# A change to a kernel

A Trainium2 kernel in raw Bass. Each change is traced through the code before it is run; then its result is given, and at the end why.

## The inputs

The reference program's inputs, by name, type and shape:

~~~text
x: float32 [4, 256, 256]
ctx_2048: float32 [4, 256, 256]
L0_xattn_Wq: float32 [256, 256]
L0_xattn_bq: float32 [256]
L0_xattn_Wk: float32 [256, 256]
L0_xattn_bk: float32 [256]
L0_xattn_Wv: float32 [256, 256]
L0_xattn_bv: float32 [256]
L0_xattn_Wo: float32 [256, 256]
L0_xattn_bo: float32 [256]
L0_ffn_G: float32 [256, 8]
L0_ffn_gate_w: float32 [8, 32, 256]
L0_ffn_up_w: float32 [8, 32, 256]
L0_ffn_down_w: float32 [8, 256, 32]
L0_ffn_lora_A: float32 [8, 16, 256]
L0_ffn_lora_B: float32 [8, 256, 16]
~~~

## The kernel

This version passes the check below. Parts that the changes do not touch are left out, as marked.

~~~python
from contextlib import ExitStack
import concourse.bass as bass
from concourse import mybir
F32 = mybir.dt.float32
F32R = mybir.dt.float32r
ALU = mybir.AluOpType
ACT = mybir.ActivationFunctionType
AX = mybir.AxisListType
P = 128
B, S, T, D = 4, 256, 256, 256
HEADS = 16
HD = D // HEADS
PAIRS = HEADS // 2
E, F, R = 8, 32, 16
EF, ER = E * F, E * R
KT = D // P
ST = S // P
TT = T // P
QUAD = 32
GROUPS = HEADS // 4
BLK = S // QUAD
EPS = 1e-5
SCALE = HD ** -0.5
NSTACK = 3
NPROB = 8
NWORK = 3
ROWS = 3 * QUAD
MROW = ROWS + HEADS
WORK_STAGES = {"xT", "k", "q", "v", "mrow", "o", "x2T", "logits", "gate", "lora", "up", "wsel",
               "wsel2", "down"}
PHASE = {
    "prep": (0, 5, 32, 58),
    "max": (17, 31, 57, 84),
    "attn": (29, 55, 82, 108),
    "post": (51, 78, 104, 122),
}
PACE = {"max": (0.6, 1.3, 1.3, 1.2), "attn": (1.3, 1.4, 1.3, 0.8)}
OFFSET = {
    "prep": {"ctx": 0, "ln1": 0.1, "k": 1, "norm1": 3, "xT": 4, "q": 6.5, "v": 8.5, "kload": 5, "qload": 11},
    "post": {"o": 2.5, "ln2": 2.6, "norm2": 8, "x2T": 9, "logits": 11.5, "gate": 12, "lora": 14, "up": 15,
             "exps": 14, "route1": 15, "route2": 16.5, "route3": 18, "route4": 19.5, "wsel": 20, "wsel2": 21.5, "down": 24},
}
LATER = {
    "vector": {"xT": 1.3, "x2T": 1.3, "k": 2, "q": 2, "v": 1.5, "pv": 1.3, "o": 2, "ln2": 2.2, "gate": 2, "up": 1.5,
               "logits": 1, "wsel": 1, "wsel2": 0.8, "down": 2},
    "scalar": {"xT": 0.5, "x2T": 0.5, "k": 1, "q": 1},
    "sync": {"k": 2.5, "q": 2.5, "kload": 0, "qload": 0, "mrow": 0.1, "down": 4},
}
def plan(engine=None):
    at = []
    for b in range(B):
        for phase, stages in OFFSET.items():
            at += [(PHASE[phase][b] + t - 8 * (name == "ctx" and b > 1), name, b, 0) for name, t in stages.items()]
        first, pace = PHASE["max"][b], PACE["max"][b]
        at += [(first + pace * h, "max", b, h) for h in range(HEADS)]
        at += [(first + pace * HEADS + 0.5, "mrow", b, 0)]
        first, pace = PHASE["attn"][b], PACE["attn"][b]
        at += [(first + pace * h, "attn", b, h) for h in range(HEADS)]
        at += [(first + pace * (4 * g + 4) + 0.5, "pv", b, g) for g in range(GROUPS)]
    later = LATER.get(engine, {})
    return [x[1:] for x in sorted(at, key=lambda x: x[0] + later.get(x[1], 0))]
def xattn_moe_kernel(nc, x, ctxT, wattn, wffn, woT, wdown, loraB, bq, bk, bv, bo, out):
    ORDER = plan()
    WORK, used = {}, 0
    for name, b, _ in ORDER:
        if name in WORK_STAGES:
            WORK[name, b] = (used % NWORK, used // NWORK)
            used += 1
    with ExitStack() as ctx:
        def sb(name, shape, dt=F32):
            return ctx.enter_context(nc.sbuf_tensor(name, shape, dt))
        def sem(name):
            return ctx.enter_context(nc.semaphore(name))
        s_bank = [ctx.enter_context(nc.psum_tensor(f"s_bank{i}", [P, ST, T], F32)) for i in range(2)]
        t_bank = [ctx.enter_context(nc.psum_tensor(f"t_bank{i}", [P, TT, S], F32)) for i in range(2)]
        u_bank = ctx.enter_context(nc.psum_tensor("u_bank", [P, 2, S], F32))
        work = [ctx.enter_context(nc.psum_tensor(f"work{i}", [P, 2, S], F32)) for i in range(NWORK)]
        WA, WF = 3 * D, 2 * EF + ER + QUAD
        wa_hi, wa_lo = sb("wa_hi", [P, KT, WA], F32R), sb("wa_lo", [P, KT, WA], F32R)
# ... lines 80 to 84 left out
        bv_sb, bo_sb = sb("bv_sb", [P, D]), sb("bo_sb", [P, D])
# ... lines 86 to 89 left out
        mhalf = sb("mhalf", [P, ST])
        xs = sb("xs", [P, B, ST, D])
        xo = sb("xo", [P, 2, ST, D])
        cT = sb("cT", [P, 2, KT, T])
        cT_hi, cT_lo = sb("cT_hi", [P, 2, KT, T], F32R), sb("cT_lo", [P, 2, KT, T], F32R)
        stats = sb("stats", [P, 2, B, ST, 6])
        mv = sb("mv", [P, 2, B, ST, 2])
        vare = sb("vare", [P, 2, B, ST])
        rstd = sb("rstd", [P, 2, B, ST])
        nbias = sb("nbias", [P, 2, B, ST])
        xn = sb("xn", [P, 2, ST, D])
        xT_hi, xT_lo = sb("xT_hi", [P, 2, KT, S], F32R), sb("xT_lo", [P, 2, KT, S], F32R)
        k_hi, k_lo = sb("k_hi", [P, KT, T], F32R), sb("k_lo", [P, KT, T], F32R)
        q_hi, q_lo = sb("q_hi", [P, KT, S], F32R), sb("q_lo", [P, KT, S], F32R)
        vaug = sb("vaug", [P, 3, TT, HEADS, QUAD])
        kstack = [sb(f"kstack{i}", [P, HEADS, T], F32R) for i in range(NSTACK)]
# ... lines 106 to 109 left out
        wa = flat_probs[:, 0:KT * WA].rearrange("p (k o) -> p k o", k=KT)
# ... lines 111 to 115 left out
        x2 = sb("x2", [P, 2, ST, D])
# ... lines 117 to 126 left out
        res = sb("res", [P, 2, ST, D])
        k_parts = nc.dram_tensor("k_parts", [2, 2, D, T], F32, kind="Internal").ap()
        q_parts = nc.dram_tensor("q_parts", [2, 2, D, S], F32, kind="Internal").ap()
        x_in = [sem(f"x_in{b}") for b in range(B)]
        c_in = [sem(f"c_in{b}") for b in range(B)]
        wk_in, wq_in, wv_in, wf_in = sem("wk_in"), sem("wq_in"), sem("wv_in"), sem("wf_in")
        bias_in, wo_in, wd_in = sem("bias_in"), sem("wo_in"), sem("wd_in")
        consts = sem("consts")
        kzero, khalf = sem("kzero"), sem("khalf")
        vones = sem("vones")
        wa_hi_ready, wa_lo_ready = sem("wa_hi_ready"), sem("wa_lo_ready")
        wf_ready = sem("wf_ready")
        work_ready = [sem(f"work_ready{i}") for i in range(NWORK)]
        work_free = [sem(f"work_free{i}") for i in range(NWORK)]
        moments = sem("moments")
        rstd_ready = sem("rstd_ready")
        xn_ready = sem("xn_ready")
# ... lines 144 to 146 left out
        c_ready = sem("c_ready")
        khi_ready, qhi_ready = sem("khi_ready"), sem("qhi_ready")
# ... lines 149 to 156 left out
        xo_ready = sem("xo_ready")
# ... lines 158 to 161 left out
        LN = {}
        for name, b, _ in ORDER:
            if name in ("ln1", "ln2"):
                LN[int(name == "ln2"), b] = len(LN)
        block = ctx.enter_context(nc.Block())
        @block.sync
        def _(sp):
            wview = wattn.rearrange("(k p) o -> p k o", p=P)
            sp.dma_start(wa[:, :, 0:D], wview[:, :, 0:D]).then_inc(wk_in, 16)
            sp.dma_start(xs[:, 0], x[0].rearrange("(t p) d -> p t d", p=P)).then_inc(x_in[0], 16)
            sp.dma_start(wa[:, :, D:2 * D], wview[:, :, D:2 * D]).then_inc(wq_in, 16)
            sp.dma_start(xs[:, 1], x[1].rearrange("(t p) d -> p t d", p=P)).then_inc(x_in[1], 16)
            sp.dma_start(wa[:, :, 2 * D:3 * D], wview[:, :, 2 * D:3 * D]).then_inc(wv_in, 16)
            def later_loads():
                sp.dma_start(wo[:], woT).then_inc(wo_in, 16)
                sp.dma_start(wf[:, :, 0:2 * EF + ER + E], wffn.rearrange("(k p) o -> p k o", p=P)).then_inc(wf_in, 16)
                for b in range(2, B):
                    sp.dma_start(xs[:, b], x[b].rearrange("(t p) d -> p t d", p=P)).then_inc(x_in[b], 16)
                sp.dma_start(wd[:], wdown.rearrange("(k p) o -> p k o", p=P)).then_inc(wd_in, 16)
                sp.dma_start(lb[:], loraB).then_inc(wd_in, 16)
            for name, b, _ in plan("sync"):
                if name == "ctx" and b >= 2:
                    sp.wait_ge(c_ready, b - 1)
                    sp.dma_start(cT[:, b % 2], ctxT[b].rearrange("(k p) t -> p k t", p=P)).then_inc(c_in[b], 16)
                if name == "k":
                    sp.wait_ge(khi_ready, b + 1)
                    sp.dma_start(k_parts[b % 2, 0].rearrange("(k p) t -> p k t", p=P), k_hi[:].bitcast(F32)).then_inc(k_stored, 16)
                    bank, turn = WORK["k", b]
                    sp.wait_ge(work_free[bank], turn + 1)
                    sp.dma_start(k_parts[b % 2, 1].rearrange("(k p) t -> p k t", p=P), k_lo[:].bitcast(F32)).then_inc(k_stored, 16)
                if name == "kload":
                    sp.wait_ge(k_stored, 32 * (b + 1))
                    if b < NSTACK:
                        sp.wait_ge(kzero, b + 1)
                    else:
                        sp.wait_ge(t_ready, HEADS * (b - NSTACK + 1))
                    for g, part in enumerate((0, 0, 1)):
                        for half in range(2):
                            src = k_parts[b % 2, part].rearrange("(p h d) t -> h d p t", h=2, d=HD)[half]
                            lo = QUAD * g + HD * half
                            dst = kstack[b % NSTACK][lo:lo + HD].bitcast(F32).rearrange("d (p h) t -> d h p t", h=2)[:, half]
                            sp.dma_start(dst, src).then_inc(k_stacked[b % NSTACK], 16)
                if name == "q":
                    sp.wait_ge(qhi_ready, b + 1)
                    sp.dma_start(q_parts[b % 2, 0].rearrange("(k p) t -> p k t", p=P), q_hi[:].bitcast(F32)).then_inc(q_stored, 16)
                    bank, turn = WORK["q", b]
                    sp.wait_ge(work_free[bank], turn + 1)
                    sp.dma_start(q_parts[b % 2, 1].rearrange("(k p) t -> p k t", p=P), q_lo[:].bitcast(F32)).then_inc(q_stored, 16)
                if name == "qload":
                    sp.wait_ge(q_stored, 32 * (b + 1))
                    if b >= NSTACK:
                        sp.wait_ge(t_ready, HEADS * (b - NSTACK + 1))
                    for g, part in enumerate((0, 1, 0)):
                        sp.dma_start(qstack[b % NSTACK][QUAD * g:QUAD * (g + 1)].bitcast(F32),
                                     q_parts[b % 2, part].rearrange("(p r) s -> r p s", r=QUAD))\
                            .then_inc(q_stacked[b % NSTACK], 16)
                    if b == 0:
                        later_loads()
# ... lines 220 to 232 left out
        def _(pool):
            chain = [0]
            def link(ins):
                chain[0] += 1
                ins.then_inc(pool_chain, 1)
                pool.wait_ge(pool_chain, chain[0])
            pool.memset(mhalf[:], -0.5).then_inc(consts, 1)
            link(pool.memset(ident[:], 0.0))
            pool.affine_select(out=ident[:], in_=ident[:], compare_op=ALU.not_equal, fill=1.0, base=0,
                               pattern=[[-1, P]], channel_multiplier=1).then_inc(consts, 1)
            pool.wait_ge(consts, 2)
            def context_parts(b):
                pool.wait_ge(c_in[b], 16)
                bank, turn = WORK["v", b - 2]
                pool.wait_ge(work_ready[bank], turn + 1)
                link(pool.tensor_scalar(cT_hi[:, b % 2], cT[:, b % 2], 1.0, None, ALU.mult))
                pool.tensor_tensor(cT_lo[:, b % 2], cT[:, b % 2], cT_hi[:, b % 2].bitcast(F32), ALU.subtract)\
                    .then_inc(c_ready, 1)
            def stack_constants(i):
                z = kstack[i][:].bitcast(F32)
                if i == 0:
                    z = z[:, HEADS // 2:]
                link(pool.memset(z, 0.0))
                if i == 0:
                    pool.wait_ge(khalf, 1)
                rows = kstack[i][ROWS:MROW]
                pool.affine_select(out=rows, in_=rows, compare_op=ALU.not_equal, fill=-1.0, base=0,
                                   pattern=[[-1, HEADS], [0, T]], channel_multiplier=1).then_inc(kzero, 1)
                pool.wait_ge(kzero, i + 1)
            def other_constants():
                link(pool.memset(sel_f[:, 0:2], 0.5))
                link(pool.memset(sel_f[:, 2], 1.0))
                for k, width in ((0, F), (1, F), (2, R)):
                    first = -width * (P // F) * k if k < 2 else 0
                    link(pool.affine_select(out=sel_f[:, k], in_=sel_f[:, k], compare_op=ALU.is_ge, fill=0.0,
                                            base=-first, pattern=[[1, P]], channel_multiplier=-width))
                    link(pool.affine_select(out=sel_f[:, k], in_=sel_f[:, k], compare_op=ALU.is_ge, fill=0.0,
                                            base=width - 1 + first, pattern=[[-1, P]], channel_multiplier=width))
                link(pool.tensor_scalar(sel[:], sel_f[:], 1.0, None, ALU.mult))
                link(pool.memset(wpad[:], 0.0))
                for e in range(E):
                    last = pool.memset(pref[:, :, e], float(E - e))
                link(last)
                link(pool.memset(wf[:, :, WF - QUAD + E:WF], 0.0))
                pool.wait_ge(wf_in, 16)
                link(pool.tensor_scalar(wf_hi[:], wf, 1.0, None, ALU.mult))
                pool.tensor_tensor(wf_lo[:], wf, wf_hi[:].bitcast(F32), ALU.subtract).then_inc(wf_ready, 1)
            stack_constants(0)
            for name, b, i in plan("gpsimd"):
                if name in ("ln1", "ln2"):
                    w = int(name == "ln2")
                    n = LN[w, b]
                    pool.wait_ge(moments, n + 1)
                    link(pool.tensor_scalar(vare[:, w, b], mv[:, w, b, :, 1], EPS, None, ALU.add))
                    ins = pool.tensor_tensor(rstd[:, w, b], vare[:, w, b], mhalf[:], ALU.pow)
                    link(ins)
                    ins = pool.tensor_tensor(nbias[:, w, b], mv[:, w, b, :, 0], rstd[:, w, b], ALU.mult)
                    link(ins)
                    pool.tensor_scalar(nbias[:, w, b], nbias[:, w, b], -1.0, None, ALU.mult).then_inc(rstd_ready, 1)
                if name == "ctx" and b >= 2:
                    context_parts(b)
                if name == "ln1" and b == 1:
                    for n in range(3):
                        pool.memset(vaug[:, n, :, :, HD:QUAD], 1.0).then_inc(vones, 1)
                    stack_constants(1)
                    other_constants()
                    stack_constants(2)
                if name == "mrow":
                    pool.wait_ge(bias_in, 64)
                    if b >= 2:
                        pool.wait_ge(moments, LN[1, b - 2] + 1)
                    for t in range(ST):
                        pool.tensor_tensor(xo[:, b % 2, t], xs[:, b, t], bo_sb[:], ALU.add).then_inc(xo_ready, 1)
        @block.scalar
        def _(act):
            act.dma_start(cT[:, 0], ctxT[0].rearrange("(k p) t -> p k t", p=P)).then_inc(c_in[0], 16)
            act.dma_start(bk_sb[:], bk).then_inc(bias_in, 16)
            act.dma_start(bq_sb[:], bq).then_inc(bias_in, 16)
            act.dma_start(bv_sb[:], bv.partition_broadcast(P)).then_inc(bias_in, 16)
            act.dma_start(bo_sb[:], bo.partition_broadcast(P)).then_inc(bias_in, 16)
            act.dma_start(cT[:, 1], ctxT[1].rearrange("(k p) t -> p k t", p=P)).then_inc(c_in[1], 16)
            for w_in, n in ((wk_in, 0), (wq_in, 1), (wv_in, 2)):
                act.wait_ge(w_in, 16)
                act.copy(wa_hi[:, :, n * D:(n + 1) * D], wa[:, :, n * D:(n + 1) * D]).then_inc(wa_hi_ready, 1)
            for name, b, i in plan("scalar"):
                if (name, b) in WORK:
                    bank, turn = WORK[name, b]
                if name in ("norm1", "norm2"):
                    w = int(name == "norm2")
                    src = x2[:, b % 2] if w else xs[:, b]
                    act.wait_ge(rstd_ready, LN[w, b] + 1)
                    if b:
                        tb, tt = WORK["x2T" if w else "xT", b - 1]
                        act.wait_ge(work_ready[tb], tt + 1)
                    for t in range(ST):
                        ins = act.activation(xn[:, w, t], src[:, t], ACT.Identity, bias=nbias[:, w, b, t:t + 1],
                                             scale=rstd[:, w, b, t:t + 1])
                    ins.then_inc(xn_ready, 1)
                if name in ("xT", "x2T"):
                    n = LN[int(name == "x2T"), b]
                    act.wait_ge(work_ready[bank], turn + 1)
                    act.copy(xT_hi[:, int(name == "x2T")], work[bank][:]).then_inc(hi_ready, 1)
                if name in ("k", "q"):
                    dst, bias, done, kept = (k_hi, bk_sb, khi_ready, k_stored) if name == "k" else (q_hi, bq_sb, qhi_ready, q_stored)
                    act.wait_ge(work_ready[bank], turn + 1)
                    act.wait_ge(bias_in, 64)
                    if b:
                        act.wait_ge(kept, 32 * b)
                    for o in range(KT):
                        ins = act.activation(dst[:, o], work[bank][:, o], ACT.Identity, bias=bias[:, o:o + 1])
                    ins.then_inc(done, 1)
                if name == "mrow":
                    act.wait_ge(work_ready[bank], turn + 1)
                    act.copy(qstack[b % NSTACK][ROWS:MROW, 0:2], work[bank][0:HEADS, 0:1].to_broadcast([HEADS, 2, S])).then_inc(work_free[bank], 1)
                if name == "attn":
                    n = HEADS * b + i
                    act.wait_ge(t_ready, n + 1)
                    if n == 0:
                        act.wait_ge(wa_lo_ready, 3)
                        act.wait_ge(wf_ready, 1)
                    if n >= NPROB:
                        act.wait_ge(pv_done, (n - NPROB) // 4 + 1)
                    act.activation(probs[:, n % NPROB], t_bank[n % 2][:], ACT.Exp, scale=SCALE).then_inc(exp_done, 1)
                if name == "exps":
                    act.wait_ge(logits_ready, b + 1)
                    act.activation(rt[:, 1], rt[:, 0], ACT.Exp).then_inc(e_ready, 1)
                if name == "gate":
                    act.wait_ge(work_ready[bank], turn + 1)
                    act.activation(th[:], work[bank][:], ACT.Tanh, scale=0.5).then_inc(th_ready, 1)
                if name == "lora":
                    act.wait_ge(work_ready[bank], turn + 1)
                    act.copy(lr[:], work[bank][:, 0]).then_inc(work_free[bank], 1)
        @block.vector
        def _(dve):
            chain = [0]
            def link(ins):
                chain[0] += 1
                ins.then_inc(dve_chain, 1)
                dve.wait_ge(dve_chain, chain[0])
            dve.memset(kstack[0][:, 0:HEADS // 2].bitcast(F32), 0.0).then_inc(khalf, 1)
            def moments_of(src, w, b):
                for t in range(ST):
                    ins = dve.bn_stats(stats[:, w, b, t], src[:, t])
                link(ins)
                for t in range(ST):
                    ins = dve.bn_aggr(mv[:, w, b, t], stats[:, w, b, t])
                ins.then_inc(moments, 1)
            def weight_parts(n):
                at = slice(n * D, (n + 1) * D)
                dve.wait_ge(wa_hi_ready, n + 1)
                dve.tensor_tensor(wa_lo[:, :, at], wa[:, :, at], wa_hi[:, :, at].bitcast(F32),
                                  ALU.subtract).then_inc(wa_lo_ready, 1)
            def wide(t):
                return t.unsqueeze(2).to_broadcast([QUAD, BLK, E])
            below, ex, key, pick1, rest, pick2 = (rt[:, n] for n in range(6))
            for name, b, i in plan("vector"):
                if (name, b) in WORK:
                    bank, turn = WORK[name, b]
                if name == "ctx" and b < 2:
                    dve.wait_ge(c_in[b], 16)
                    link(dve.tensor_copy(cT_hi[:, b], cT[:, b]))
                    dve.tensor_tensor(cT_lo[:, b], cT[:, b], cT_hi[:, b].bitcast(F32), ALU.subtract).then_inc(c_ready, 1)
                if name == "ln1":
                    dve.wait_ge(x_in[b], 16)
                    moments_of(xs[:, b], 0, b)
                    if b == 0:
                        weight_parts(0)
                        weight_parts(1)
                    if b == 1:
                        weight_parts(2)
                if name in ("xT", "x2T"):
                    w = int(name == "x2T")
                    dve.wait_ge(hi_ready, LN[w, b] + 1)
                    dve.tensor_tensor(xT_lo[:, w], work[bank][:], xT_hi[:, w].bitcast(F32), ALU.subtract)\
                        .then_inc(work_free[bank], 1)
                if name in ("k", "q"):
                    hi, lo, bias, up, kept = (k_hi, k_lo, bk_sb, khi_ready, k_stored) if name == "k" else \
                        (q_hi, q_lo, bq_sb, qhi_ready, q_stored)
                    dve.wait_ge(up, b + 1)
                    if b:
                        dve.wait_ge(kept, 32 * b)
                    for o in range(KT):
                        ins = dve.scalar_tensor_tensor(out=lo[:, o], in0=work[bank][:, o], scalar=bias[:, o:o + 1],
                                                       in1=hi[:, o].bitcast(F32), op0=ALU.add, op1=ALU.subtract)
                    ins.then_inc(work_free[bank], 1)
                if name == "v":
                    dve.wait_ge(work_ready[bank], turn + 1)
                    dve.wait_ge(bias_in, 64)
                    if b >= 3:
                        dve.wait_ge(pv_done, GROUPS * (b - 2))
                    for t in range(TT):
                        ins = dve.tensor_tensor(vaug[:, b % 3, t, :, 0:HD],
                                                work[bank][:, t].rearrange("p (h d) -> p h d", d=HD),
                                                bv_sb[:].rearrange("p (h d) -> p h d", d=HD), ALU.add)
# ... lines 427 to 431 left out
                if name == "pv":
# ... lines 433 to 439 left out
                    if i % 2:
                        dve.wait_ge(u_read, n + 1)
                        if b and i == 1:
                            ob, ot = WORK["o", b - 1]
                            dve.wait_ge(work_ready[ob], ot + 1)
                        dve.transpose(attnT[:, i // 2], un[:, i // 2]).then_inc(attn_ready, 1)
                if name == "o":
                    dve.wait_ge(work_ready[bank], turn + 1)
                    dve.wait_ge(xo_ready, ST * (b + 1))
                    ins = dve.tensor_tensor(x2[:, b % 2], work[bank][:], xo[:, b % 2], ALU.add)
                    ins.then_inc(work_free[bank], 1)
# ... lines 451 to 454 left out
                if name == "logits":
                    dve.wait_ge(work_ready[bank], turn + 1)
                    dve.transpose(logT[:], work[bank][0:QUAD, 0]).then_inc(work_free[bank], 1)
                    dve.wait_ge(work_free[bank], turn + 1)
                    logit = logT[:, :, 0:E]
                    link(dve.tensor_reduce(r1[:, 0], logit, AX.X, ALU.max))
                    dve.tensor_tensor(below, logit, wide(r1[:, 0]), ALU.subtract).then_inc(logits_ready, 1)
                    dve.wait_ge(logits_ready, b + 1)
                    link(dve.scalar_tensor_tensor(out=key, in0=below, scalar=0.0, in1=pref[:], op0=ALU.is_equal,
# ... lines 464 to 514 left out
        def _(pe):
            def product(dst, left, right, terms=((0, 0), (0, 1), (1, 0))):
                steps = [(k, i, j) for i, j in terms for k in range(KT)]
                for n, (k, i, j) in enumerate(steps):
                    ins = pe.matmul(dst, left(i, k), right(j, k), start=(n == 0), stop=(n == len(steps) - 1))
                return ins
            wap, wfp, cp = (wa_hi, wa_lo), (wf_hi, wf_lo), (cT_hi, cT_lo)
            xp = (xT_hi, xT_lo)
            for name, b, i in plan("tensor"):
# ... lines 524 to 528 left out
                if name in ("xT", "x2T"):
                    w = int(name == "x2T")
                    if LN[w, b] == 0:
                        pe.wait_ge(consts, 2)
                    pe.wait_ge(xn_ready, LN[w, b] + 1)
                    for k in range(KT):
                        for t in range(ST):
                            ins = pe.transpose(dst[:, k, t * P:(t + 1) * P], xn[:, w, t, k * P:(k + 1) * P], ident[:])
                    ins.then_inc(work_ready[bank], 1)
                if name == "k":
                    pe.wait_ge(wa_lo_ready, 1)
                    pe.wait_ge(c_ready, b + 1)
                    for o in range(KT):
                        ins = product(dst[:, o], lambda i, k: wap[i][:, k, o * P:(o + 1) * P], lambda j, k: cp[j][:, b % 2, k])
                    ins.then_inc(work_ready[bank], 1)
                if name == "q":
                    pe.wait_ge(wa_lo_ready, 2)
                    xb, xt_ = WORK["xT", b]
                    pe.wait_ge(work_free[xb], xt_ + 1)
                    for o in range(KT):
                        ins = product(dst[:, o], lambda i, k: wap[i][:, k, D + o * P:D + (o + 1) * P],
                                      lambda j, k: xp[j][:, 0, k])
                    ins.then_inc(work_ready[bank], 1)
                if name == "v":
                    pe.wait_ge(wa_lo_ready, 3)
                    for t in range(TT):
                        ins = product(dst[:, t], lambda i, k: cp[i][:, b % 2, k, t * P:(t + 1) * P],
                                      lambda j, k: wap[j][:, k, 2 * D:3 * D])
                    ins.then_inc(work_ready[bank], 1)
                if name == "max":
                    n = HEADS * b + i
                    if i == 0:
                        pe.wait_ge(k_stacked[b % NSTACK], 96 * (b // NSTACK + 1))
                        pe.wait_ge(q_stacked[b % NSTACK], 48 * (b // NSTACK + 1))
                    if n >= 2:
                        pe.wait_ge(max_done, n - 1)
# ... lines 565 to 569 left out
                if name == "mrow":
                    pe.wait_ge(max_done, HEADS * (b + 1))
                    for t in range(ST):
                        ins = pe.transpose(dst[0:HEADS, 0, t * P:(t + 1) * P], rowmax[:, b % 2, t], ident[:])
                    ins.then_inc(work_ready[bank], 1)
                if name == "attn":
                    n = HEADS * b + i
                    if n >= 2:
                        pe.wait_ge(exp_done, n - 1)
                    if i == 0:
                        mb, mt = WORK["mrow", b]
                        pe.wait_ge(work_free[mb], mt + 1)
                    elif i == 4:
                        pe.wait_ge(mrow_ready[b], 16)
                    ks, qs = kstack[b % NSTACK], qstack[b % NSTACK]
                    for t in range(TT):
                        ins = pe.matmul(t_bank[n % 2][:, t], ks[0:MROW, i, t * P:(t + 1) * P], qs[0:MROW, i // 2],
                                        start=True, stop=True)
                    ins.then_inc(t_ready, 1)
                if name == "pv":
                    n = GROUPS * b + i
                    pe.wait_ge(exp_done, HEADS * b + 4 * i + 4)
                    if n:
                        pe.wait_ge(u_read, n)
                    if i == 0:
                        vb, vt = WORK["v", b]
                        pe.wait_ge(work_free[vb], vt + 1)
                        pe.wait_ge(vones, 3)
                    for t in range(TT):
                        for j in range(4):
# ... lines 600 to 604 left out
                if name == "o":
                    pe.wait_ge(wo_in, 16)
                    pe.wait_ge(attn_ready, 2 * (b + 1))
                    for t in range(ST):
                        for k in range(2):
                            ins = pe.matmul(dst[:, t], attnT[:, k, t * P:(t + 1) * P], wo[:, k], start=(k == 0),
                                            stop=(k == 1))
                    ins.then_inc(work_ready[bank], 1)
                if name in ("logits", "gate", "up", "lora"):
                    if name == "logits":
                        pe.wait_ge(wf_ready, 1)
                        xb, xt_ = WORK["x2T", b]
                        pe.wait_ge(work_free[xb], xt_ + 1)
                    first, width, tiles = {"gate": (0, P, 2), "up": (EF, P, 2), "lora": (2 * EF, P, 1),
                                           "logits": (2 * EF + ER, QUAD, 1)}[name]
                    for o in range(tiles):
                        at = first + o * P
                        ins = product(dst[0:width, o], lambda i, k: wfp[i][:, k, at:at + width],
                                      lambda j, k: xp[j][:, 1, k])
                    ins.then_inc(work_ready[bank], 1)
                if name in ("wsel", "wsel2"):
                    pe.wait_ge(wT_ready, b + 1)
                    for o, k in enumerate((0, 1) if name == "wsel" else (2,)):
                        for n, part in enumerate((wT_hi, wT_lo)):
                            ins = pe.matmul(dst[:, o], sel[:, k], part[:], start=(n == 0), stop=(n == 1))
                    ins.then_inc(work_ready[bank], 1)
                if name == "down":
                    if b == 0:
                        pe.wait_ge(wd_in, 32)
                    for st in ("wsel", "wsel2"):
                        sb_, s_t = WORK[st, b]
                        pe.wait_ge(work_free[sb_], s_t + 1)
                    for t in range(ST):
# ... lines 638 to 640 left out
                        ins = pe.matmul(dst[:, t], lrw[:, at], lb[:], start=False, stop=True)
                    ins.then_inc(work_ready[bank], 1)
def kernel(**inputs):
    import numpy as np
# ... lines 645 to 663 left out
    for name, v in arrays.items():
        arrays[name] = v = np.ascontiguousarray(v)
        args.append(nc.dram_tensor(name, v.shape, mybir.dt.from_np(v.dtype), kind="ExternalInput").ap())
    args.append(nc.dram_tensor("out", [B, S, D], F32, kind="ExternalOutput").ap())
# ... lines 668 to 671 left out
~~~

## The check

Each version is built for the chip and then run in the instruction-level simulator with its race detector on. The run must end, and the outputs must be finite and agree with the reference within bounds. A version can fail by a data race, a semaphore race, a deadlock, NaN or inf, wrong values, a read of memory that it has not written, or a refusal by the build. The simulator fills memory that was never written with NaN and refuses most reads of bytes that still belong to an earlier tile.

## Change 1, to the kernel above

~~~diff
--- before.py
+++ after.py
@@ -36,7 +36,7 @@
 }
 PACE = {"max": (0.6, 1.3, 1.3, 1.2), "attn": (1.3, 1.4, 1.3, 0.8)}
 OFFSET = {
-    "prep": {"ctx": 0, "ln1": 0.1, "k": 1, "norm1": 3, "xT": 4, "q": 6.5, "v": 8.5, "kload": 5, "qload": 11},
+    "prep": {"ctx": 0.5, "ln1": 0.1, "k": 1, "norm1": 2, "xT": 3, "q": 6, "v": 8.5, "kload": 6, "qload": 7},
     "post": {"o": 2.5, "ln2": 2.6, "norm2": 8, "x2T": 9, "logits": 11.5, "gate": 12, "lora": 14, "up": 15,
              "exps": 14, "route1": 15, "route2": 16.5, "route3": 18, "route4": 19.5, "wsel": 20, "wsel2": 21.5, "down": 24},
 }
@@ -46,11 +46,19 @@
     "scalar": {"xT": 0.5, "x2T": 0.5, "k": 1, "q": 1},
     "sync": {"k": 2.5, "q": 2.5, "kload": 0, "qload": 0, "mrow": 0.1, "down": 4},
 }
+CONSTANTS = {
+    "zeros": (-2, 14, 22), "minus": (3, 17, 25), "ones": (13,), "consts": (18,),
+    "wk": (0.6,), "wq": (3.5,), "wv": (4,),
+}
+OWN = {
+    "prep": {n: (0, 0, -8, -8) if n == "ctx" else (0, 0, 0, 0) for n in OFFSET["prep"]},
+    "post": {n: (0, 0, 0, 0) for n in OFFSET["post"]},
+}
 def plan(engine=None):
-    at = []
+    at = [(t, name, n, 0) for name, places in CONSTANTS.items() for n, t in enumerate(places)]
     for b in range(B):
         for phase, stages in OFFSET.items():
-            at += [(PHASE[phase][b] + t - 8 * (name == "ctx" and b > 1), name, b, 0) for name, t in stages.items()]
+            at += [(PHASE[phase][b] + t + OWN[phase][name][b], name, b, 0) for name, t in stages.items()]
         first, pace = PHASE["max"][b], PACE["max"][b]
         at += [(first + pace * h, "max", b, h) for h in range(HEADS)]
         at += [(first + pace * HEADS + 0.5, "mrow", b, 0)]
@@ -66,6 +74,7 @@
         if name in WORK_STAGES:
             WORK[name, b] = (used % NWORK, used // NWORK)
             used += 1
+    WEIGHTS = {name: (n, slice(n * D, (n + 1) * D)) for n, name in enumerate(("wk", "wq", "wv"))}
     with ExitStack() as ctx:
         def sb(name, shape, dt=F32):
             return ctx.enter_context(nc.sbuf_tensor(name, shape, dt))
@@ -96,7 +105,6 @@
         mv = sb("mv", [P, 2, B, ST, 2])
         vare = sb("vare", [P, 2, B, ST])
         rstd = sb("rstd", [P, 2, B, ST])
-        nbias = sb("nbias", [P, 2, B, ST])
         xn = sb("xn", [P, 2, ST, D])
         xT_hi, xT_lo = sb("xT_hi", [P, 2, KT, S], F32R), sb("xT_lo", [P, 2, KT, S], F32R)
         k_hi, k_lo = sb("k_hi", [P, KT, T], F32R), sb("k_lo", [P, KT, T], F32R)
@@ -130,9 +138,10 @@
         x_in = [sem(f"x_in{b}") for b in range(B)]
         c_in = [sem(f"c_in{b}") for b in range(B)]
         wk_in, wq_in, wv_in, wf_in = sem("wk_in"), sem("wq_in"), sem("wv_in"), sem("wf_in")
-        bias_in, wo_in, wd_in = sem("bias_in"), sem("wo_in"), sem("wd_in")
+        bias_in, value_bias_in = sem("bias_in"), sem("value_bias_in")
+        wo_in, wd_in = sem("wo_in"), sem("wd_in")
         consts = sem("consts")
-        kzero, khalf = sem("kzero"), sem("khalf")
+        kzero, khalf, kminus = sem("kzero"), sem("khalf"), sem("kminus")
         vones = sem("vones")
         wa_hi_ready, wa_lo_ready = sem("wa_hi_ready"), sem("wa_lo_ready")
         wf_ready = sem("wf_ready")
@@ -167,11 +176,14 @@
         @block.sync
         def _(sp):
             wview = wattn.rearrange("(k p) o -> p k o", p=P)
+            sp.dma_start(xs[:, 0], x[0].rearrange("(t p) d -> p t d", p=P)).then_inc(x_in[0], 16)
             sp.dma_start(wa[:, :, 0:D], wview[:, :, 0:D]).then_inc(wk_in, 16)
-            sp.dma_start(xs[:, 0], x[0].rearrange("(t p) d -> p t d", p=P)).then_inc(x_in[0], 16)
             sp.dma_start(wa[:, :, D:2 * D], wview[:, :, D:2 * D]).then_inc(wq_in, 16)
+            sp.dma_start(cT[:, 1], ctxT[1].rearrange("(k p) t -> p k t", p=P)).then_inc(c_in[1], 16)
+            sp.dma_start(wa[:, :, 2 * D:3 * D], wview[:, :, 2 * D:3 * D]).then_inc(wv_in, 16)
             sp.dma_start(xs[:, 1], x[1].rearrange("(t p) d -> p t d", p=P)).then_inc(x_in[1], 16)
-            sp.dma_start(wa[:, :, 2 * D:3 * D], wview[:, :, 2 * D:3 * D]).then_inc(wv_in, 16)
+            sp.dma_start(bv_sb[:], bv.partition_broadcast(P)).then_inc(value_bias_in, 16)
+            sp.dma_start(bo_sb[:], bo.partition_broadcast(P)).then_inc(value_bias_in, 16)
             def later_loads():
                 sp.dma_start(wo[:], woT).then_inc(wo_in, 16)
                 sp.dma_start(wf[:, :, 0:2 * EF + ER + E], wffn.rearrange("(k p) o -> p k o", p=P)).then_inc(wf_in, 16)
@@ -184,13 +196,15 @@
                     sp.wait_ge(c_ready, b - 1)
                     sp.dma_start(cT[:, b % 2], ctxT[b].rearrange("(k p) t -> p k t", p=P)).then_inc(c_in[b], 16)
                 if name == "k":
-                    sp.wait_ge(khi_ready, b + 1)
+                    sp.wait_ge(khi_ready, KT * (b + 1))
                     sp.dma_start(k_parts[b % 2, 0].rearrange("(k p) t -> p k t", p=P), k_hi[:].bitcast(F32)).then_inc(k_stored, 16)
                     bank, turn = WORK["k", b]
                     sp.wait_ge(work_free[bank], turn + 1)
                     sp.dma_start(k_parts[b % 2, 1].rearrange("(k p) t -> p k t", p=P), k_lo[:].bitcast(F32)).then_inc(k_stored, 16)
                 if name == "kload":
                     sp.wait_ge(k_stored, 32 * (b + 1))
+                    if b == 0:
+                        sp.wait_ge(khalf, 1)
                     if b < NSTACK:
                         sp.wait_ge(kzero, b + 1)
                     else:
@@ -202,7 +216,7 @@
                             dst = kstack[b % NSTACK][lo:lo + HD].bitcast(F32).rearrange("d (p h) t -> d h p t", h=2)[:, half]
                             sp.dma_start(dst, src).then_inc(k_stacked[b % NSTACK], 16)
                 if name == "q":
-                    sp.wait_ge(qhi_ready, b + 1)
+                    sp.wait_ge(qhi_ready, KT * (b + 1))
                     sp.dma_start(q_parts[b % 2, 0].rearrange("(k p) t -> p k t", p=P), q_hi[:].bitcast(F32)).then_inc(q_stored, 16)
                     bank, turn = WORK["q", b]
                     sp.wait_ge(work_free[bank], turn + 1)
@@ -248,17 +262,20 @@
                 link(pool.tensor_scalar(cT_hi[:, b % 2], cT[:, b % 2], 1.0, None, ALU.mult))
                 pool.tensor_tensor(cT_lo[:, b % 2], cT[:, b % 2], cT_hi[:, b % 2].bitcast(F32), ALU.subtract)\
                     .then_inc(c_ready, 1)
+                pool.wait_ge(c_ready, b + 1)
             def stack_constants(i):
                 z = kstack[i][:].bitcast(F32)
                 if i == 0:
                     z = z[:, HEADS // 2:]
-                link(pool.memset(z, 0.0))
+                pool.memset(z, 0.0).then_inc(kzero, 1)
+                pool.wait_ge(kzero, i + 1)
+            def own_rows(i):
                 if i == 0:
                     pool.wait_ge(khalf, 1)
                 rows = kstack[i][ROWS:MROW]
                 pool.affine_select(out=rows, in_=rows, compare_op=ALU.not_equal, fill=-1.0, base=0,
-                                   pattern=[[-1, HEADS], [0, T]], channel_multiplier=1).then_inc(kzero, 1)
-                pool.wait_ge(kzero, i + 1)
+                                   pattern=[[-1, HEADS], [0, T]], channel_multiplier=1).then_inc(kminus, 1)
+                pool.wait_ge(kminus, i + 1)
             def other_constants():
                 link(pool.memset(sel_f[:, 0:2], 0.5))
                 link(pool.memset(sel_f[:, 2], 1.0))
@@ -277,57 +294,46 @@
                 pool.wait_ge(wf_in, 16)
                 link(pool.tensor_scalar(wf_hi[:], wf, 1.0, None, ALU.mult))
                 pool.tensor_tensor(wf_lo[:], wf, wf_hi[:].bitcast(F32), ALU.subtract).then_inc(wf_ready, 1)
-            stack_constants(0)
+                pool.wait_ge(wf_ready, 1)
             for name, b, i in plan("gpsimd"):
                 if name in ("ln1", "ln2"):
                     w = int(name == "ln2")
                     n = LN[w, b]
                     pool.wait_ge(moments, n + 1)
                     link(pool.tensor_scalar(vare[:, w, b], mv[:, w, b, :, 1], EPS, None, ALU.add))
-                    ins = pool.tensor_tensor(rstd[:, w, b], vare[:, w, b], mhalf[:], ALU.pow)
-                    link(ins)
-                    ins = pool.tensor_tensor(nbias[:, w, b], mv[:, w, b, :, 0], rstd[:, w, b], ALU.mult)
-                    link(ins)
-                    pool.tensor_scalar(nbias[:, w, b], nbias[:, w, b], -1.0, None, ALU.mult).then_inc(rstd_ready, 1)
+                    pool.tensor_tensor(rstd[:, w, b], vare[:, w, b], mhalf[:], ALU.pow).then_inc(rstd_ready, 1)
+                    pool.wait_ge(rstd_ready, n + 1)
                 if name == "ctx" and b >= 2:
                     context_parts(b)
-                if name == "ln1" and b == 1:
+                if name == "minus":
+                    own_rows(b)
+                if name == "zeros":
+                    stack_constants(b)
+                if name == "ones":
                     for n in range(3):
                         pool.memset(vaug[:, n, :, :, HD:QUAD], 1.0).then_inc(vones, 1)
-                    stack_constants(1)
+                    pool.wait_ge(vones, 3)
+                if name == "consts":
                     other_constants()
-                    stack_constants(2)
                 if name == "mrow":
-                    pool.wait_ge(bias_in, 64)
+                    pool.wait_ge(value_bias_in, 32)
                     if b >= 2:
                         pool.wait_ge(moments, LN[1, b - 2] + 1)
                     for t in range(ST):
                         pool.tensor_tensor(xo[:, b % 2, t], xs[:, b, t], bo_sb[:], ALU.add).then_inc(xo_ready, 1)
+                    pool.wait_ge(xo_ready, ST * (b + 1))
         @block.scalar
         def _(act):
             act.dma_start(cT[:, 0], ctxT[0].rearrange("(k p) t -> p k t", p=P)).then_inc(c_in[0], 16)
             act.dma_start(bk_sb[:], bk).then_inc(bias_in, 16)
             act.dma_start(bq_sb[:], bq).then_inc(bias_in, 16)
-            act.dma_start(bv_sb[:], bv.partition_broadcast(P)).then_inc(bias_in, 16)
-            act.dma_start(bo_sb[:], bo.partition_broadcast(P)).then_inc(bias_in, 16)
-            act.dma_start(cT[:, 1], ctxT[1].rearrange("(k p) t -> p k t", p=P)).then_inc(c_in[1], 16)
-            for w_in, n in ((wk_in, 0), (wq_in, 1), (wv_in, 2)):
-                act.wait_ge(w_in, 16)
-                act.copy(wa_hi[:, :, n * D:(n + 1) * D], wa[:, :, n * D:(n + 1) * D]).then_inc(wa_hi_ready, 1)
             for name, b, i in plan("scalar"):
                 if (name, b) in WORK:
                     bank, turn = WORK[name, b]
-                if name in ("norm1", "norm2"):
-                    w = int(name == "norm2")
-                    src = x2[:, b % 2] if w else xs[:, b]
-                    act.wait_ge(rstd_ready, LN[w, b] + 1)
-                    if b:
-                        tb, tt = WORK["x2T" if w else "xT", b - 1]
-                        act.wait_ge(work_ready[tb], tt + 1)
-                    for t in range(ST):
-                        ins = act.activation(xn[:, w, t], src[:, t], ACT.Identity, bias=nbias[:, w, b, t:t + 1],
-                                             scale=rstd[:, w, b, t:t + 1])
-                    ins.then_inc(xn_ready, 1)
+                if name in WEIGHTS:
+                    n, at = WEIGHTS[name]
+                    act.wait_ge((wk_in, wq_in, wv_in)[n], 16)
+                    act.copy(wa_hi[:, :, at], wa[:, :, at]).then_inc(wa_hi_ready, 1)
                 if name in ("xT", "x2T"):
                     n = LN[int(name == "x2T"), b]
                     act.wait_ge(work_ready[bank], turn + 1)
@@ -335,12 +341,11 @@
                 if name in ("k", "q"):
                     dst, bias, done, kept = (k_hi, bk_sb, khi_ready, k_stored) if name == "k" else (q_hi, bq_sb, qhi_ready, q_stored)
                     act.wait_ge(work_ready[bank], turn + 1)
-                    act.wait_ge(bias_in, 64)
+                    act.wait_ge(bias_in, 32)
                     if b:
                         act.wait_ge(kept, 32 * b)
                     for o in range(KT):
-                        ins = act.activation(dst[:, o], work[bank][:, o], ACT.Identity, bias=bias[:, o:o + 1])
-                    ins.then_inc(done, 1)
+                        act.activation(dst[:, o], work[bank][:, o], ACT.Identity, bias=bias[:, o:o + 1]).then_inc(done, 1)
                 if name == "mrow":
                     act.wait_ge(work_ready[bank], turn + 1)
                     act.copy(qstack[b % NSTACK][ROWS:MROW, 0:2], work[bank][0:HEADS, 0:1].to_broadcast([HEADS, 2, S])).then_inc(work_free[bank], 1)
@@ -377,11 +382,6 @@
                 for t in range(ST):
                     ins = dve.bn_aggr(mv[:, w, b, t], stats[:, w, b, t])
                 ins.then_inc(moments, 1)
-            def weight_parts(n):
-                at = slice(n * D, (n + 1) * D)
-                dve.wait_ge(wa_hi_ready, n + 1)
-                dve.tensor_tensor(wa_lo[:, :, at], wa[:, :, at], wa_hi[:, :, at].bitcast(F32),
-                                  ALU.subtract).then_inc(wa_lo_ready, 1)
             def wide(t):
                 return t.unsqueeze(2).to_broadcast([QUAD, BLK, E])
             below, ex, key, pick1, rest, pick2 = (rt[:, n] for n in range(6))
@@ -395,11 +395,22 @@
                 if name == "ln1":
                     dve.wait_ge(x_in[b], 16)
                     moments_of(xs[:, b], 0, b)
-                    if b == 0:
-                        weight_parts(0)
-                        weight_parts(1)
-                    if b == 1:
-                        weight_parts(2)
+                if name in WEIGHTS:
+                    n, at = WEIGHTS[name]
+                    dve.wait_ge(wa_hi_ready, n + 1)
+                    dve.tensor_tensor(wa_lo[:, :, at], wa[:, :, at], wa_hi[:, :, at].bitcast(F32),
+                                      ALU.subtract).then_inc(wa_lo_ready, 1)
+                if name in ("norm1", "norm2"):
+                    w = int(name == "norm2")
+                    src = x2[:, b % 2] if w else xs[:, b]
+                    dve.wait_ge(rstd_ready, LN[w, b] + 1)
+                    if b:
+                        tb, tt = WORK["x2T" if w else "xT", b - 1]
+                        dve.wait_ge(work_ready[tb], tt + 1)
+                    for t in range(ST):
+                        ins = dve.tensor_scalar(xn[:, w, t], src[:, t], mv[:, w, b, t, 0:1], rstd[:, w, b, t:t + 1],
+                                                ALU.subtract, ALU.mult)
+                    ins.then_inc(xn_ready, 1)
                 if name in ("xT", "x2T"):
                     w = int(name == "x2T")
                     dve.wait_ge(hi_ready, LN[w, b] + 1)
@@ -408,16 +419,16 @@
                 if name in ("k", "q"):
                     hi, lo, bias, up, kept = (k_hi, k_lo, bk_sb, khi_ready, k_stored) if name == "k" else \
                         (q_hi, q_lo, bq_sb, qhi_ready, q_stored)
-                    dve.wait_ge(up, b + 1)
                     if b:
                         dve.wait_ge(kept, 32 * b)
                     for o in range(KT):
+                        dve.wait_ge(up, KT * b + o + 1)
                         ins = dve.scalar_tensor_tensor(out=lo[:, o], in0=work[bank][:, o], scalar=bias[:, o:o + 1],
                                                        in1=hi[:, o].bitcast(F32), op0=ALU.add, op1=ALU.subtract)
                     ins.then_inc(work_free[bank], 1)
                 if name == "v":
                     dve.wait_ge(work_ready[bank], turn + 1)
-                    dve.wait_ge(bias_in, 64)
+                    dve.wait_ge(value_bias_in, 32)
                     if b >= 3:
                         dve.wait_ge(pv_done, GROUPS * (b - 2))
                     for t in range(TT):
@@ -579,6 +590,8 @@
                     if i == 0:
                         mb, mt = WORK["mrow", b]
                         pe.wait_ge(work_free[mb], mt + 1)
+                        if b < NSTACK:
+                            pe.wait_ge(kminus, b + 1)
                     elif i == 4:
                         pe.wait_ge(mrow_ready[b], 16)
                     ks, qs = kstack[b % NSTACK], qstack[b % NSTACK]
~~~

### Trace

1. Inventory, in diff order.
   - `OFFSET["prep"]`: ctx 0→0.5, norm1 3→2, xT 4→3, q 6.5→6, kload 5→6, qload 11→7.
   - New `CONSTANTS` stages and `OWN` table, read by `plan`. `LATER` and `PHASE` appear as unchanged context.
   - `WEIGHTS` maps wk, wq, wv to slices of `wa`.
   - `nbias` dropped. Semaphores `value_bias_in` and `kminus` added.
   - Sync: loads reordered, and cT[:, 1], bv and bo move in from scalar. khi_ready and qhi_ready waits become `KT * (b + 1)`. kload b=0 also waits `khalf`.
   - Pool: kstack zeroing split from rows 96:112 (`own_rows`). rstd chain shortened, extra self-waits added, vaug ones and constants become plan stages.
   - Scalar: weight copies become stages, norm leaves, `bias_in` 64→32, one increment per o in k and q.
   - Vector: weight_parts become stages, norm arrives as tensor_scalar, and k and q wait per o.
   - Tensor: attn i==0 waits `kminus` for b<3.

2. Work banks come from `ORDER`. The first entries are k0 at 1, xT0 at 3, q0 at 6, k1 at 6, xT1 at 8, v0 at 8.5, q1 at 11, v1 at 13.5, mrow0 at 27.1. The sort is stable and b=0 is appended first, so q0 precedes k1. The (bank, turn) pairs are k0 (0,0), xT0 (1,0), q0 (2,0), k1 (0,1), xT1 (1,1), v0 (2,1), q1 (0,2), v1 (1,2), mrow0 (2,2). Do other engines keep the tie? Scalar has q0 and k1 both at 7, vector both at 8, sync both at 8.5, each again with q0 first. That agrees.

3. Vector's early order: ln1_0 0.1, ctx0 0.5, wk 0.6, norm1_0 2, k0 3, wq 3.5, wv 4, xT0 4.3, ln1_1 5.1, ctx1 5.5, norm1_1 7, q0 8, k1 8. Norm1_0 needs rstd_ready 1, which Pool's ln1_0 at 0.1 gives after `moments` 1. k0 needs khi_ready 1, from scalar k0, which needs PE k0. PE k0 needs wa_lo_ready 1 and c_ready 1, both issued earlier on vector. No cycle here.

4. Scalar's early order: wk 0.6, k0 2, wq 3.5 (tied with xT0 at 3.5, constants first), xT0, wv 4, q0 7, k1 7. wq waits only on a load. PE q0 needs wa_lo_ready 2 and work_free[1] ≥ 1, both reached by vector at 3.5 and 4.3. Scalar q0 and vector q0 can therefore complete.

5. Norm on vector: `(src - mean) * rstd` equals the old scale and bias form. mv was written by vector, and the rstd_ready wait follows Pool's wait on `moments`, so bn_aggr had completed. For b=1 the overwrite of xn[:, 0] waits work_ready[1] ≥ 1, so the transposes are done. The two [P,1] scalars are both fp32, and all is in SBUF. The values are sound.

6. kstack: `pool.memset(z, 0.0).then_inc(kzero, 1)` precedes the loads through `kzero`, and for stack 0 vector's half through `khalf`. kload writes rows 0:96 and own_rows writes 96:112, so they are disjoint. attn reads rows 0:112 after `kminus`. The max matmul's row range is in left-out lines, so nothing is claimed on it.

7. Biases: k and q use bk and bq, two loads, 32. v and mrow use `value_bias_in` 32 for bv and bo. Both counts match.

8. Scalar and vector in k/q now overlap. Scalar o=0 increments khi_ready to 1 and goes on to read `work[bank][:, 1]`. Vector passes `dve.wait_ge(up, KT * b + o + 1)` at 1 and reads `work[bank][:, 0]`. The work tensor is 2·256·4 = 2048 bytes, one bank. The Trainium skill (PSUM) says ScalarE and VectorE reading the same bank and quadrant together raise PSUM_COLLISION, reads against reads included. Nothing printed orders those two reads. On the chip this is a hazard. The bytes are disjoint and both accesses read, so a detector that looks for conflicting bytes would have nothing to flag. This stands as a possible fault.

9. Sync order next. Does each load follow its store in the same stream? `LATER["sync"]` adds 2.5 to k and q and 0 to kload and qload. For b=0: k store 1+2.5 = 3.5, kload 6, which is the right way round. q store 6+2.5 = 8.5, qload 0+7 = 7. So qload now comes before the q store. Before the change these were 9 and 11.

10. Follow sync for b=0. After k and kload it reaches qload: `sp.wait_ge(q_stored, 32 * (b + 1))`, a wait for 32. The printed increments of q_stored are the two dma_starts in the same program's `if name == "q"` branch, each 16, with value 0 so far. Those are issued only at position 8.5, after the wait. One sequencer runs its stream in order, so sync never gets past it. Could another engine increment q_stored? In the printed code of scalar, vector, Pool and tensor it appears only as `kept` in waits.

11. Other batches: b=1 has q store 13.5 against qload 12, b=2 40.5 against 39, b=3 66.5 against 65. Each is inverted in the same way, with no earlier surplus to meet the count. Stalled sync also never runs `later_loads()`, so wf_in stays 0 and Pool stops in other_constants. PE max i=0 waits `q_stacked[0]` ≥ 48, which only qload supplies. The outputs are never produced.

12. Weighing. The stall of step 10 needs no timing: every schedule has sync waiting on its own later stores. The shared-bank reads of step 8 happen earlier in time, but count only if two reads are treated as a conflict. The certain fault is the self-wait, so the expected failure is a hang, with a bank conflict report as the lesser possibility.

Verdict before the run: it deadlocks (chance of passing: 2 in 100).

### Result

The version failed with a data race.

~~~text
PsumBankConflict: PSUM bank conflict (core 0): DVE READ(work0) and the earlier Activation READ(work0) both use PSUM bank 5, partitions 0-31, and nothing orders them: the earlier instruction is Activation instruction #6 and engine DVE is only synchronized with Activation instructions through #5.
Prior Instruction I-320 : ACT Activation out=[dt.float32r@k_hi_set+256:[[512, 128], [1, 256]]] in=[dt.float32@work0_set+256:[[512, 128], [1, 256]], dt.float32@bk_sb_set+1:[[2, 128], [1, 1]], 1, 0] func=ActivationFunctionType.Identity  update:S[khi_ready]++1
Current Instruction I-612 : DVE TensorScalarPtr wait:S[khi_ready]>=1 out=[dt.float32r@k_lo_set:[[512, 128], [1, 256]]] in=[dt.float32@work0_set:[[512, 128], [1, 256]], dt.float32@bk_sb_set:[[2, 128], [1, 1]], dt.float32@k_hi_set:[[512, 128], [1, 256]]] op0=AluOpType.add reverse0=False op1=AluOpType.subtract reverse1=False apply_transpose=False is_tensor_scalar_addr=False is_scalar_tensor_tensor=True is_tensor_tensor_scan=False negate_second_output=False 
~~~

## Trying a fix

Step 8 found this fault: Activation I-320 is the `o` = 1 read of work0, DVE I-612 the `o` = 0 read released by `khi_ready` >= 1, both in bank 5. The shared k/q loop needs both Activation reads finished. Steps 9 to 11 add the inverted q store, mended through `LATER`.

~~~diff
--- before.py
+++ after.py
@@ -45,5 +45,5 @@
                "logits": 1, "wsel": 1, "wsel2": 0.8, "down": 2},
     "scalar": {"xT": 0.5, "x2T": 0.5, "k": 1, "q": 1},
-    "sync": {"k": 2.5, "q": 2.5, "kload": 0, "qload": 0, "mrow": 0.1, "down": 4},
+    "sync": {"k": 2.5, "q": 0.5, "kload": 0, "qload": 0, "mrow": 0.1, "down": 4},
 }
 CONSTANTS = {
@@ -422,6 +422,6 @@
                     if b:
                         dve.wait_ge(kept, 32 * b)
+                    dve.wait_ge(up, KT * (b + 1))
                     for o in range(KT):
-                        dve.wait_ge(up, KT * b + o + 1)
                         ins = dve.scalar_tensor_tensor(out=lo[:, o], in0=work[bank][:, o], scalar=bias[:, o:o + 1],
                                                        in1=hi[:, o].bitcast(F32), op0=ALU.add, op1=ALU.subtract)
~~~

Waiting for `KT * (b + 1)` puts both vector reads of k and q behind both scalar reads, and the count is met by the two increments per batch. With 0.5, the q store sits at 6.5, 11.5, 38.5 and 64.5, before qload at 7, 12, 39 and 65, and still after kload, whose inputs do not depend on q. The remaining risk is a fault in the moved norm or in left-out lines, such as the rows that the max matmul reads. Chance of passing: 85 in 100.

The patched version passed the check.

The pass bears out the whole-batch wait and the q store placed before `qload`; neither hunk ran alone, so the pass does not prove either separately, and the patched version was not run on a chip. The patch cures the fault. It gives up the overlap of vector's `o` = 0 read with scalar's `o` = 1 read, and leaves scalar's increment per `o` without a separate reader. `qload` keeps its offset of 7.

## Why change 1 failed

The deciding rule is in the message and in the Trainium skill's PSUM page: accesses by two engines to one bank and quadrant need an order, even when both are reads and the columns are disjoint. Before the change, the only increment came from the last activation of the loop, and vector waited for it before its own loop, so no vector read could start earlier.

The second fault, found in the trace, follows another rule: a wait that only later instructions of the same stream can satisfy never ends.

On a chip the results would be at risk if the reads overlap: the same page reports `PSUM_COLLISION` and mostly wrong data for colliding readers.

The trace in hindsight. Step 8 found the exact pair of accesses and the exact skill rule. It then discounted them with "a detector that looks for conflicting bytes would have nothing to flag". That was assumed: the checker works by bank and counts reads against reads. Step 12 carried the error on by treating the conflict as only possible and the hang as the expected failure. Yet a missing order is found from the semaphores, without a timed overlap. It also comes first: sync stalls at `qload` of b=0, which stands after `kload`, and `kload` waits for the `k_lo` store that vector's k of b=0 releases through `work_free`. Step 4's claim that the q pair "can therefore complete" holds for its waits; q has the same unordered reads, which step 8 covers.

The hang of steps 9 to 11 recounts correctly. The run stopped earlier, so that hang was not seen. The patched version does not have it: with `"q": 0.5` the store of b=0 is at 6.5 and the load at 7.

To carry over. When a completion signal is split so that a second engine may start on one half of a PSUM tensor, check whether both halves share a bank. If two different engines touch the same quadrant of that bank, even only reading at disjoint columns, they need an order.
